# A change to a kernel

A Trainium2 kernel in raw Bass. Each change is traced through the code before it is run; then its result is given, and at the end why.

## The inputs

The reference program's inputs, by name, type and shape:

~~~text
x: float32 [625, 512]
src: int32 [10625]
dst: int32 [10625]
edge_type_3: int32 [10625]
node_type_3: int32 [625]
L0_gnn_W_rel: float32 [3, 512, 512]
L0_gnn_b_rel: float32 [3, 512]
L0_gnn_W_self: float32 [3, 512, 512]
L0_gnn_b_self: float32 [3, 512]
L0_mix_Wqkv: float32 [1536, 512]
L0_mix_temperature: float32 [8, 1, 1]
L0_mix_Wproj: float32 [512, 512]
L0_mix_bproj: float32 [512]
L0_ffn_switch_w: float32 [16, 512]
L0_ffn_switch_b: float32 [16]
L0_ffn_expert_w: float32 [16, 512, 512]
L0_ffn_expert_b: float32 [16, 512]
~~~

## The kernel

This version passes the check below. Parts that the changes do not touch are left out, as marked.

~~~python
import concourse.bass as bass
from concourse import mybir
from contextlib import ExitStack
def gps_layer_kernel(
    nc: bass.Bass,
    x: bass.AP,
    src: bass.AP,
    dst: bass.AP,
    edge_type: bass.AP,
    node_type: bass.AP,
    W_rel: bass.AP,
    b_rel: bass.AP,
# ... lines 13 to 23 left out
):
    F32, F16, I32, U32 = mybir.dt.float32, mybir.dt.float16, mybir.dt.int32, mybir.dt.uint32
# ... lines 26 to 28 left out
    P = 128
    N, D = x.shape
    NE = src.shape[0]
    R = W_rel.shape[0]
    NTY = W_self.shape[0]
    H = temperature.shape[0]
    DH = D // H
    EX = switch_w.shape[0]
    CAP = int(1.2 * N / EX)
    NT = (N + P - 1) // P
    TAIL = N - (NT - 1) * P
    NP = NT * P
    KC = D // P
    HP = D // P
    EPS = 1e-5
    WS = 256.0
    RS = 1.0 / WS
    WIN = 32
# ... lines 47 to 49 left out
    GE = J * P
    NG = -(-NE // GE)
    NG += NG % 2
    EPAD = NG * GE
    EC = 85
    EP = NE // EC
    assert EP * EC == NE and EP <= P and NE + GE <= EPAD
    NOKEY = 5000.0
# ... lines 58 to 64 stand in the diff
            return ctx.enter_context(nc.sbuf_tensor(name, shape, dt))
        def sem(name):
            return ctx.enter_context(nc.semaphore(name))
        NSTAGE, NSPLIT = 3, 4
        x_sb = sb("x_sb", [P, NT, D], F32)
        xs = sb("xs", [P, NT, D], F32)
# ... lines 71 to 75 left out
        early = sb("early", [P, 12288], F32)
        k_sb = early[:, 0:2560].rearrange("p (t d) -> p t d", t=NT)
        v_sb = early[:, 2560:5120].rearrange("p (t d) -> p t d", t=NT)
        q_sb = early[:, 5120:7680].rearrange("p (t d) -> p t d", t=NT)
        qnT = early[:, 7680:10240].rearrange("p (g n) -> p g n", g=HP)
        projT = early[:, 10240:12288].rearrange("p (g n) -> p g n", g=HP)
# ... lines 82 to 112 stand in the diff
        sel_row = sb("sel_row", [P, NTY + 1, P], F16)
        brow = sb("brow", [P, D], F32)
# ... lines 115 to 128 left out
        stats = sb("stats", [P, NT, 6], F32)
        mv = sb("mv", [P, NT, 2], F32)
        sd = sb("sd", [P, 4, NT], F32)
        den = sb("den", [P, 2, NT, H], F32)
# ... lines 133 to 145 stand in the diff
            return [("turn", m, kc) for kc in range(KC)]
        def directs(m):
# ... lines 148 to 150 left out
        def weave(main, between):
            done, mixed = 0, []
            for i, task in enumerate(main):
                upto = -(-len(between) * (i + 1) // len(main))
                mixed += [task] + between[done:upto]
                done = upto
# ... lines 157 to 166 stand in the diff
        TASKS += [("p", g) for g in range(HP)]
        TASKS += weave(tiles("y"), directs("s0"))
# ... lines 169 to 183 stand in the diff
                self.filled, self.act, self.dve = sem(name + "_filled"), sem(name + "_act"), sem(name + "_dve")
            def add(self, task, readers):
                self.first[task] = len(self.readers)
                self.readers.append(readers)
            def bank(self, task):
                return self.banks[self.first[task] % len(self.banks)]
            def count(self, u, reader):
                return sum(reader in r for r in self.readers[:u + 1])
            def wait_filled(self, eng, task):
                eng.wait_ge(self.filled, self.first[task] + 1)
            def wait_act(self, eng, task):
                eng.wait_ge(self.act, self.count(self.first[task], "A"))
            def wait_free(self, eng, task):
                u = self.first[task] - len(self.banks)
                if u >= 0:
                    self.wait_use(eng, u)
            def wait_emptied(self, eng, task):
                self.wait_use(eng, self.first[task])
            def wait_use(self, eng, u):
                if "D" in self.readers[u]:
                    eng.wait_ge(self.dve, self.count(u, "D"))
                else:
                    eng.wait_ge(self.act, self.count(u, "A"))
        tr, mr = Ring(tbank, "turn"), Ring(mbank, "prod")
        MM_READERS = {"k": "A", "q": "A", "v": "D", "r": "AD", "s": "D"}
        for task in TASKS:
# ... lines 210 to 223 stand in the diff
                for t in range(NT):
                    for r in range(NTY):
# ... lines 226 to 229 left out
        place = [(whi[i][:], wlo[i][:]) for i in range(NSPLIT)]
        def kdn(ap):
            return ap.rearrange("p (k n) -> p k n", k=KC)
        for o in (8192, 10240):
            place.append((kdn(early[:, o:o + 1024].bitcast(F16)), kdn(early[:, o + 1024:o + 2048].bitcast(F16))))
# ... lines 235 to 247 stand in the diff
            return ("self", NT - 1, int(m[1])) if m[0] == "s" else ("mm", m, NT - 1)
        BEFORE = {}
# ... lines 250 to 256 left out
        s_const = sem("constants")
        s_edge = sem("edges_in")
        s_step = sem("dve_step")
        s_mv = sem("variance_ready")
        s_sd = sem("deviation_ready")
# ... lines 262 to 272 left out
        s_gk = sem("group_keys_in")
        s_oh = sem("onehots_ready")
# ... lines 275 to 280 stand in the diff
        s_cum = sem("positions_ready")
# ... lines 282 to 297 stand in the diff
        def stage_of(m):
            return stage[MATS.index(m) % NSTAGE]
        def wait_stage(eng, m):
            i = MATS.index(m)
            eng.wait_ge(s_w[i % NSTAGE], 16 * (i // NSTAGE + 1))
# ... lines 303 to 306 left out
        def wait_split(eng, m):
            if ("turn", m, KC - 1) in tr.first:
                tr.wait_emptied(eng, ("turn", m, KC - 1))
            else:
                eng.wait_ge(s_dlo, DIRECT.index(("direct", m, 1)) + 1)
# ... lines 312 to 320 stand in the diff
                if t == NT - 1:
                    sp.wait_ge(s_const, 2)
                sp.dma_start(x_sb[0:rows(t), t, :], x[t * P:t * P + rows(t), :]).then_inc(s_x[t], 16)
# ... lines 324 to 330 left out
            for i, m in enumerate(MATS):
                if i >= NSTAGE:
                    old = MATS[i - NSTAGE]
                    if ("turn", old, KC - 1) in tr.first:
                        tr.wait_filled(sp, ("turn", old, KC - 1))
                    else:
                        sp.wait_ge(s_dlo, DIRECT.index(("direct", old, 1)) + 1)
# ... lines 338 to 346 stand in the diff
            def link(ins):
                steps[0] += 1
                ins.then_inc(s_pool, 1)
                pool.wait_ge(s_pool, steps[0])
            link(nc.gpsimd.memset(ident[:], 0.0))
            nc.gpsimd.affine_select(out=ident[:], in_=ident[:], compare_op=ALU.not_equal, fill=1.0, base=0,
                                    pattern=[[-1, P]], channel_multiplier=1).then_inc(s_const, 1)
            nc.gpsimd.memset(x_sb[:, NT - 1, :], 0.0).then_inc(s_const, 1)
# ... lines 355 to 373 left out
            pool.dma_start(swb[:], switch_b.unsqueeze(0).to_broadcast([P, EX])).then_inc(s_par, 16)
# ... lines 375 to 377 left out
            nc.gpsimd.affine_select(out=sel_rel[:], in_=sel_rel[:], compare_op=ALU.not_equal, fill=WS,
                                    base=-(N - (NT - 1) * P), pattern=[[-1000, R], [1, P]], channel_multiplier=1000)
            nc.gpsimd.affine_select(out=sel_row[:, 0:NTY, :], in_=sel_row[:, 0:NTY, :], compare_op=ALU.not_equal,
                                    fill=WS, base=-R, pattern=[[-1, NTY], [0, P]], channel_multiplier=1)
            nc.gpsimd.affine_select(out=sel_row[:, NTY, :], in_=sel_row[:, NTY, :], compare_op=ALU.not_equal,
# ... lines 383 to 391 stand in the diff
            pool.dma_start(key_dram[1, 0:NE].rearrange(flat, c=EC), ef[0:EP, 3, :]).then_inc(s_kst, 16)
            for k in range(2):
                pool.dma_start(key_dram[k:k + 1, NE:EPAD], padk).then_inc(s_kst, 16)
# ... lines 395 to 399 left out
            with pool.Fori(0, NW) as w:
                start = pool.value_load(limi[0:1, bass.ds(w, 1)], min_val=0, max_val=NE)
# ... lines 402 to 442 stand in the diff
                tr.wait_free(pe, task)
                for i, chunk in enumerate(chunks):
                    last = nc.tensor.transpose(tr.bank(task)[:, i, :], chunk, ident[:])
                last.then_inc(tr.filled, 1)
            def row_chunks(rows_of):
                return [rows_of[:, kc * P:(kc + 1) * P] for kc in range(KC)]
# ... lines 449 to 469 left out
            def self_product(t, r):
                u = mr.first[("self", 0, r)]
                pe.wait_ge(mr.dve, t * NTY + mr.count(u - 3, "D"))
                split_product(mr.bank(("self", 0, r))[:], f"s{r}", bass.ds(t * P, P), sel_row[:, r, :])\
                    .then_inc(mr.filled, 1)
            pe.wait_ge(s_const, 1)
            for task in TASKS:
# ... lines 477 to 497 left out
                elif kind == "kv":
                    mr.wait_free(pe, task)
                    mr.wait_emptied(pe, ("mm", "k", NT - 1))
                    mr.wait_emptied(pe, ("mm", "v", NT - 1))
                    for g in range(HP):
                        c = slice(g * P, (g + 1) * P)
                        for t in range(NT):
                            last = nc.tensor.matmul(mr.bank(task)[:, c], v_sb[:, t, c], k_sb[:, t, c],
                                                    start=(t == 0), stop=(t == NT - 1))
                    last.then_inc(mr.filled, 1)
# ... lines 508 to 517 stand in the diff
                    if i == 0:
                        pe.wait_ge(s_cnt, 1)
                        nc.tensor.matmul(abank[0][:, 0:NW], onesf[:], cnt[:], start=True, stop=True)\
                            .then_inc(s_cntp, 1)
                elif kind == "p":
                    if i == 0:
                        mr.wait_emptied(pe, ("kv",))
                        tr.wait_emptied(pe, ("turn", "p", KC - 1))
# ... lines 526 to 528 left out
                elif kind == "y":
# ... lines 530 to 536 left out
                    for part in (brow_hi, brow_lo):
                        last = nc.tensor.matmul(mr.bank(task)[:], sel_row[:, NTY, :], part[:],
                                                start=False, stop=False, skip_group_check=True)
                    last.then_inc(mr.filled, 1)
                elif kind == "ab":
                    for r in range(NTY):
                        wait_split(pe, f"s{r}")
                    pe.wait_ge(s_lim, 1)
                    ordered = pe.value_load(limi[0:1, NW:NW + 1], min_val=0, max_val=1)
# ... lines 546 to 556 stand in the diff
                                pe.wait_ge(s_abf, pair * 2 + b + 1)
                                for o in range(2):
# ... lines 559 to 567 left out
                elif kind == "sw":
                    tr.wait_free(pe, task)
                    for kc in range(KC):
                        last = nc.tensor.transpose(tr.bank(task)[:, 0, kc * EX:(kc + 1) * EX],
# ... lines 572 to 587 stand in the diff
                elif kind == "lo":
                    tr.wait_emptied(pe, ("lx", i))
                    for kc in range(KC):
                        last = nc.tensor.matmul(abank[0][:, i * EX:(i + 1) * EX], xfT[:, i % 2, kc, :],
# ... lines 592 to 597 stand in the diff
                            last = nc.tensor.matmul(abank[1][:, t * EX:(t + 1) * EX],
# ... lines 599 to 615 stand in the diff
        @block.scalar
        def _(act):
            def flat(bank):
                return bank[:].rearrange("p k n -> p (k n)")
            act.wait_ge(s_mv, 1)
# ... lines 621 to 631 stand in the diff
                    bank = tr.bank(task)
                    if kind == "turn" and task[1] == "p":
                        ins = nc.scalar.activation(projT[:, i, :], flat(bank), ACT.Copy)
                    elif kind == "turn":
                        ins = nc.scalar.activation(hi_of(task[1])[:, i, :], flat(bank), ACT.Copy, scale=WS)
                    elif kind == "x":
                        ins = nc.scalar.activation(xhi[:, :, i * P:(i + 1) * P], bank[:], ACT.Copy)
                    elif kind == "qt":
                        ins = nc.scalar.activation(qnT[:, :, i * P:(i + 1) * P], bank[:], ACT.Copy)
# ... lines 641 to 653 stand in the diff
                        wait_place(act, m)
                        wait_stage(act, m)
# ... lines 656 to 658 left out
                elif kind == "bias":
                    act.wait_ge(s_par, 9 * 16)
                    nc.scalar.activation(brow_hi[:], brow[:], ACT.Copy, scale=WS).then_inc(s_bhi, 1)
                elif kind == "mm" and task[1][0] in "kqr":
                    m = task[1]
                    mr.wait_filled(act, task)
                    if m[0] == "r":
                        nc.scalar.activation(xr[:, 0, int(m[1]) * NT + i, :], mr.bank(task)[:], ACT.Copy,
                                             scale=RS).then_inc(mr.act, 1)
                    else:
                        nc.scalar.activation((k_sb if m == "k" else q_sb)[:, i, :], mr.bank(task)[:], ACT.Relu,
                                             scale=RS * RS).then_inc(mr.act, 1)
                elif kind == "ks":
                    mr.wait_filled(act, task)
                    nc.scalar.activation(ksumB, mr.bank(task)[:], ACT.Copy).then_inc(mr.act, 1)
                elif kind == "p":
                    mr.wait_filled(act, task)
# ... lines 676 to 682 stand in the diff
                        v = abank[b][:, 0:NT * R * WIN].rearrange("p (s r d) -> p s r d", s=NT, r=R)
                        nc.scalar.activation(counts[:, :, :, bass.ds(w * WIN, WIN)], v, ACT.Copy)\
# ... lines 685 to 692 left out
                    with act.Else():
                        with act.Fori(0, NW // 2) as pair:
# ... lines 695 to 703 stand in the diff
                elif kind == "ex" and i == KC - 1:
                    e, u = task[1], ("ex", task[1])
                    if e >= 2:
                        mr.wait_emptied(act, ("ex", e - 2))
# ... lines 708 to 716 stand in the diff
            def link(ins):
                steps[0] += 1
                ins.then_inc(s_step, 1)
                dve.wait_ge(s_step, steps[0])
            V = nc.vector
            def deviation(c, n):
                link(V.reciprocal(sd[:, 2, c:c + n], sd[:, 1, c:c + n]))
                link(V.tensor_tensor(sd[:, 2, c:c + n], sd[:, 2, c:c + n], sd[:, 0, c:c + n], ALU.mult))
                link(V.tensor_tensor(sd[:, 2, c:c + n], sd[:, 2, c:c + n], sd[:, 1, c:c + n], ALU.add))
                link(V.reciprocal(sd[:, 3, c:c + n], sd[:, 2, c:c + n]))
# ... lines 727 to 790 left out
            for task in TASKS:
# ... lines 792 to 851 left out
                elif kind == "ab":
# ... lines 853 to 867 left out
                    with dve.Else():
                        with dve.Fori(0, NW) as w:
                            with dve.Fori(0, NG // 2) as gp:
                                for o in range(2):
                                    dve.wait_ge(s_ohf, w * NG + gp * 2 + o + 1)
                                    kg = gkeys[:, :, bass.ds(gp * 2 + o, 1), :]
                                    onehots(o, w, kg[:, 0], kg[:, 1].rearrange("p w j -> p j w"))
# ... lines 875 to 897 stand in the diff
                                         abank[0][:, 0:NT * EX].rearrange("p (t e) -> p t e", t=NT),
                                         swb[:].unsqueeze(1).to_broadcast([P, NT, EX]), ALU.add))
# ... lines 900 to 905 left out
                    V.tensor_tensor(oh16[:], ie, rt[:, 2, :].unsqueeze(2).to_broadcast([P, NT, EX]),
                                    ALU.is_equal).then_inc(s_oh16, 1)
                    V.tensor_tensor(lg[:, 2, :, :], lg[:, 0, :, :], top, ALU.subtract).then_inc(s_exd, 1)
                elif kind == "route":
# ... lines 910 to 914 left out
                    link(V.tensor_scalar(rt[:, 4, :], rt[:, 3, :], float(CAP), None, ALU.is_lt))
                    link(V.tensor_scalar(rt[:, 5, :], rt[:, 2, :], float(EX), None, ALU.add))
# ... lines 917 to 960 stand in the diff
def kernel(**inputs):
    import numpy as _np
# ... lines 963 to 967 left out
    for name in _INS:
        a = _np.ascontiguousarray(inputs[name])
        arrays[f"in_{name}_dram"] = a
        args.append(nc.dram_tensor(f"in_{name}_dram", a.shape, _mybir.dt.from_np(a.dtype), kind="ExternalInput").ap())
    shape = inputs['x'].shape
    args.append(nc.dram_tensor("out_0_dram", shape, _mybir.dt.float32, kind="ExternalOutput").ap())
# ... lines 974 to 976 left out
~~~

## The check

Each version is built for the chip and then run in the instruction-level simulator with its race detector on. The run must end, and the outputs must be finite and agree with the reference within bounds. A version can fail by a data race, a semaphore race, a deadlock, NaN or inf, wrong values, a read of memory that it has not written, or a refusal by the build. The simulator fills memory that was never written with NaN and refuses most reads of bytes that still belong to an earlier tile. The race detector takes semaphore waits and drains, with what follows from them, as order. Queue order serves between TensorE's matmuls and transposes, except in the row-tile case below; on another engine it does not order a compute instruction's write after an earlier compute instruction's read, whatever the distance. It also counts as data races, when nothing orders them, two engines on one PSUM bank and 32-partition quadrant, reads included; two matmuls from different row tiles of one tiling mode into one bank and quadrant; and two Pool instructions in which different Q7 cores both read or both write the same 16 partitions, the cores being counted from each operand's start partition. A wait on an engine's compute instruction covers its earlier compute instructions. Most reads of SBUF or PSUM bytes last written under another tensor's name are refused, padding included.

## Change 1, to the kernel above

~~~diff
--- before.py
+++ after.py
@@ -58,7 +58,9 @@
     CS = 48
     HALF = 64
     NBT = EX // 2
-    OOB = 100000.0
+    EH = EX // 2
+    assert CAP <= CS and EH * CS <= D
+    OOB = 100000
     ctx = ExitStack()
     with ctx:
         def sb(name, shape, dt):
@@ -82,31 +84,30 @@
         onehot_s = early[:, 0:3200].bitcast(F16).rearrange("p (b j n) -> p b j n", b=2, j=J)
         onehot_d = early[:, 3200:3680].bitcast(F16).rearrange("p (b j r d) -> p b j r d", b=2, j=J, r=R)
         bias_tok = early[:, 0:2560].rearrange("p (t d) -> p t d", t=NT)
-        gath = early[:, 2560:5120].rearrange("p (t d) -> p t d", t=NT)
+        xf = early[:, 2560:5120].bitcast(F16).rearrange("p (h t d) -> p h t d", h=2, t=NT)
         xfT = early[:, 5120:6144].rearrange("p (b k n) -> p b k n", b=2, k=KC)
         ylow = early[:, 6144:7168].rearrange("p (b d) -> p b d", b=2)
         yexp = early[:, 7168:8192].rearrange("p (b d) -> p b d", b=2)
         prod = xs[:, 0:2, :]
         Pm = xs[:, 0:HP, :]
         xr = sb("xr", [P, 2, R * NT, D], F16)
-        buf_sb = xr[:].rearrange("p h t d -> p (h t d)")[:, 0:NBT * D * 2].bitcast(F32)\
-            .rearrange("p (i d) -> p i d", i=NBT)
+        slot_of = xr[:].rearrange("p h t d -> p (h t d)")[:, 0:NT * EX * CS].rearrange("p (t s) -> p t s", t=NT)
         at_sb = sb("at_sb", [P, R * NT, NP], F16)
         bT = at_sb[:].rearrange("p t n -> p (t n)")[:, 0:KC * EX * P]\
             .rearrange("p (k e c) -> p k e c", k=KC, e=EX)
         attnT = sb("attnT", [P, HP, P], F32)
         ksumB = xs[:, NT - 1, :]
+        k_sum = xs[:, NT - 2, :]
         pre = at_sb[:].rearrange("p t n -> p (t n)").bitcast(F32)
-        zero = pre[:, 0:D]
-        edges = pre[:, D:D + 4 * EC].bitcast(I32).rearrange("p (a c) -> p a c", a=4)
-        ef = pre[:, D + 4 * EC:D + 8 * EC].rearrange("p (a c) -> p a c", a=4)
-        cmp = pre[:, D + 8 * EC:D + 10 * EC].rearrange("p (a c) -> p a c", a=2)
-        padk = pre[0:1, D + 10 * EC:D + 10 * EC + EPAD - NE]
+        edges = pre[:, 0:4 * EC].bitcast(I32).rearrange("p (a c) -> p a c", a=4)
+        ef = pre[:, 4 * EC:8 * EC].rearrange("p (a c) -> p a c", a=4)
+        cmp = pre[:, 8 * EC:10 * EC].rearrange("p (a c) -> p a c", a=2)
+        padk = pre[0:1, 10 * EC:10 * EC + EPAD - NE]
         ident = sb("ident", [P, P], F32)
         onesf = sb("onesf", [P, P], F32)
         ones16 = sb("ones16", [P, P], F16)
         tri16 = sb("tri16", [P, P], F16)
-        iota_s = sb("iota_s", [P, NP], F16)
+        iota_s = sb("iota_s", [P, EX * CS], F16)
         iota_d = sb("iota_d", [P, R, NP], F16)
         iota_e = sb("iota_e", [P, EX], F32)
         sel_rel = sb("sel_rel", [P, R, P], F16)
@@ -133,13 +134,15 @@
         lg = sb("lg", [P, 4, NT, EX], F32)
         oh16 = sb("oh16", [P, NT, EX], F16)
         rt = sb("rt", [P, 12, NT], F32)
-        slots = sb("slots", [P, 3, NT], I32)
+        slots = sb("slots", [P, 2, NT], I32)
+        token = sb("token", [P, NT, 2], F32)
+        owner = sb("owner", [P, NBT, 2], F32)
+        nobody = sb("nobody", [P, NBT, 2], I32)
         tbank = [ctx.enter_context(nc.psum_tensor(f"tbank{i}", [P, KC, P], F32)) for i in range(3)]
         mbank = [ctx.enter_context(nc.psum_tensor(f"mbank{i}", [P, D], F32)) for i in range(3)]
         abank = [ctx.enter_context(nc.psum_tensor(f"abank{i}", [P, D], F32)) for i in range(2)]
         key_dram = nc.dram_tensor("key_scratch", (2, EPAD), F32, kind="Internal").ap()
-        buf_dram = nc.dram_tensor("buf_scratch", (EX * CS, D), F32, kind="Internal").ap()
-        y_dram = nc.dram_tensor("y_scratch", (EX * CS, D), F32, kind="Internal").ap()
+        owner_dram = nc.dram_tensor("owner_scratch", (NBT * P, 2), F32, kind="Internal").ap()
         EXPERTS = [f"e{e}" for e in range(EX)]
         MATS = ["k", "v", "q", "r0", "p", "r1", "r2", "s0", "s1", "s2"] + EXPERTS
         def turns(m):
@@ -157,10 +160,10 @@
             return mixed
         def expert(e):
             return [("ex", e, kc) for kc in range(KC)]
-        AHEAD = 8
+        AHEAD = 9
         TASKS = turns("k") + tiles("x") + weave(tiles("mm", "k"), turns("v"))
         TASKS += weave(tiles("mm", "v"), turns("q") + [("bias",)])
-        TASKS += [("kv",), ("ks",)]
+        TASKS += [("ks",), ("kv",)]
         TASKS += weave(tiles("mm", "q"), directs("r0") + [("edge",)] + turns("p"))
         TASKS += weave(tiles("mm", "r0"), directs("r1") + tiles("den"))
         TASKS += weave(tiles("mm", "r1"), directs("r2") + tiles("qt") + [("lim",)])
@@ -169,15 +172,29 @@
         TASKS += weave(tiles("mm", "r2"), directs("s1") + directs("s2") + turns("e0") + [("sw",)] + turns("e1"))
         TASKS += turns("e2")
         TASKS += [("ab",)]
-        TASKS += [("agg", 0)] + turns("e3") + [("agg", 1), ("lx", 0)] + turns("e4") + [("agg", 2), ("lo", 0), ("lx", 1)]
-        TASKS += turns("e5")[0:3] + [("agg", 3), ("lo", 1), ("lx", 2)] + turns("e5")[3:4] + turns("e6")[0:2]
-        TASKS += [("agg", 4), ("lo", 2), ("lx", 3)] + turns("e6")[2:4] + [("lo", 3)] + turns("e7")[0:2] + [("lx", 4)]
-        TASKS += [("lo", 4), ("cum",)] + turns("e7")[2:4] + [("route",)]
-        TASKS += [("bt", 0)]
+        AGGPARTS = 5
+        between = [[t] for t in turns("e3") + turns("e4") + turns("e5") + turns("e6")]
+        for t in range(NT):
+            for part in range(AGGPARTS):
+                TASKS += [("agg", t, part)]
+                if part >= 1 and between:
+                    TASKS += between.pop(0)
+                if part == 2 and t >= 1:
+                    TASKS += [("lx", t - 1)]
+                if part == 3 and t >= 1:
+                    TASKS += [("lo", t - 1)]
+        TASKS += turns("e7") + [("lx", NT - 1), ("lo", NT - 1), ("cum",)] + turns("e8") + [("route",)]
+        def dispatch(half):
+            return [("dp", half, part, kc) for kc in range(KC) for part in range(2)]
+        TASKS += dispatch(0)
+        beside = dispatch(1)
         for e in range(EX):
-            if e % 2 == 0 and e // 2 + 1 < NBT:
-                TASKS += [("bt", e // 2 + 1)]
-            TASKS += weave(expert(e), turns(f"e{e + AHEAD}") if e + AHEAD < EX else [])
+            other = turns(f"e{e - 1 + AHEAD}") if 1 <= e <= EX - AHEAD else []
+            if e < 4:
+                other = other + beside[2 * e:2 * e + 2]
+            TASKS += weave(expert(e), other)
+            if 1 <= e <= NT:
+                TASKS += [("base", e - 1)]
         class Ring:
             def __init__(self, banks, name):
                 self.banks, self.readers, self.first = banks, [], {}
@@ -210,14 +227,18 @@
             kind = task[0]
             if kind == "turn":
                 tr.add(task, "A" if task[1] == "p" else "AD")
-            elif kind in ("x", "bt"):
+            elif kind == "x":
                 tr.add(task, "AD")
+            elif kind == "dp":
+                tr.add(task, "D" if task[2] else "A")
             elif kind in ("qt", "sw", "lx"):
                 tr.add(task, "A")
             elif kind == "mm":
                 mr.add(task, MM_READERS[task[1][0]])
-            elif kind in ("kv", "y", "agg"):
+            elif kind in ("kv", "y"):
                 mr.add(task, "D")
+            elif kind == "agg" and task[2] == AGGPARTS - 1:
+                mr.add(("agg", task[1]), "D")
             elif kind in ("ks", "p"):
                 mr.add(task, "A")
             elif kind == "ab":
@@ -235,13 +256,15 @@
         place.append((kdn(xhi[:].rearrange("p k n -> p (k n)")[:, 0:KC * D]),
                       kdn(xlo[:].rearrange("p k n -> p (k n)")[:, 0:KC * D])))
         xr_flat = xr[:].rearrange("p h t d -> p (h t d)")
-        behind = NBT * D * 2
-        place.append((kdn(xr_flat[:, behind:behind + KC * D]), kdn(xr_flat[:, behind + KC * D:behind + 2 * KC * D])))
+        for i in range(2):
+            o = NT * EX * CS + i * 2 * KC * D
+            place.append((kdn(xr_flat[:, o:o + KC * D]), kdn(xr_flat[:, o + KC * D:o + 2 * KC * D])))
         PLACE = {"k": 0, "v": 1, "q": 2, "r0": 3, "r1": 0, "r2": 1, "s0": 2, "s1": 3, "s2": 4,
-                 "e0": 5, "e1": 0, "e2": 1, "e3": 2, "e4": 3, "e5": 4, "e6": 6, "e7": 7}
+                 "e0": 5, "e1": 0, "e2": 1, "e3": 2, "e4": 3, "e5": 4, "e6": 6, "e7": 7, "e8": 8}
         for e in range(AHEAD, EX):
             PLACE[f"e{e}"] = PLACE[f"e{e - AHEAD}"]
-        FREED = {4: ("y", NT - 1), 5: ("y", NT - 1), 6: ("self", NT - 1, NTY - 1), 7: ("agg", NT - 1)}
+        FREED = {4: ("y", NT - 1), 5: ("y", NT - 1), 6: ("self", NT - 1, NTY - 1), 7: ("agg", NT - 1),
+                 8: ("agg", NT - 1)}
         def last_use(m):
             if m[0] == "e":
                 return ("ex", int(m[1:]))
@@ -275,6 +298,7 @@
         s_ohf = sem("onehots_free")
         s_ab = sem("window_summed")
         s_abf = sem("window_bank_free")
+        s_ksum = sem("keys_summed")
         s_qn = sem("queries_scaled")
         s_lgp = sem("logits_ready")
         s_oh16 = sem("routes_ready")
@@ -282,16 +306,18 @@
         s_exd = sem("logits_shifted")
         s_exp = sem("exp_ready")
         s_slot = sem("slots_ready")
-        s_zero = sem("buffers_zeroed")
-        s_scat = sem("tokens_scattered")
-        s_buf = sem("buffers_in")
+        s_xhi = sem("tokens_hi")
+        s_xlo = sem("tokens_lo")
+        s_sel = sem("slot_onehots_ready")
+        s_init = sem("owners_cleared")
+        s_scat = sem("owners_scattered")
+        s_own = sem("owners_in")
         s_bt = sem("token_bias_in")
-        s_yst = [sem(f"expert_out{i}") for i in range(2)]
-        s_g = sem("tokens_gathered")
-        s_fin = sem("result_ready")
+        s_base = sem("base_ready")
+        s_add = sem("results_added")
+        s_scaled = sem("results_scaled")
         s_out = sem("stored")
         s_pool = sem("pool_step")
-        N_CONST = 6
         block = ctx.enter_context(nc.Block())
         def rows(t):
             return TAIL if t == NT - 1 else P
@@ -312,9 +338,11 @@
         def wait_place(eng, m):
             if BEFORE[m] is not None:
                 mr.wait_filled(eng, BEFORE[m])
-        def store_expert(eng, e):
-            mr.wait_emptied(eng, ("ex", e))
-            eng.dma_start(y_dram[e * CS:(e + 1) * CS, :], yexp[0:CS, e % 2, :]).then_inc(s_yst[e % 2], 16)
+        def slots_in(task):
+            return tr.bank(task)[:].rearrange("p k n -> p (k n)")[:, 0:EH * CS]
+        def dispatched(task):
+            _, half, part, kc = task
+            return bT[:, kc, half * EH:(half + 1) * EH, part * HALF:part * HALF + CS]
         @block.sync
         def _(sp):
             for t in range(NT):
@@ -338,9 +366,10 @@
                 sp.dma_start(stage_of(m)[:], source[m].rearrange("(k p) n -> p k n", p=P))\
                   .then_inc(s_w[i % NSTAGE], 16)
             for t in range(NT):
-                sp.wait_ge(s_fin, t + 1)
-                sp.dma_start(out[t * P:t * P + rows(t), :], gath[0:rows(t), t, :]).then_inc(s_out, 16)
+                sp.wait_ge(s_base, t + 1)
+                sp.dma_start(out[t * P:t * P + rows(t), :], x_sb[0:rows(t), t, :]).then_inc(s_out, 16)
             sp.wait_ge(s_out, 16 * NT)
+            sp.wait_ge(s_add, 16 * NBT)
         @block.gpsimd
         def _(pool):
             steps = [0]
@@ -383,9 +412,18 @@
                                     fill=RS, base=-R - NTY, pattern=[[0, P]], channel_multiplier=1)
             nc.gpsimd.memset(attnT[:], 0.0)
             nc.gpsimd.memset(onesf[:], 1.0).then_inc(s_const, 1)
-            nc.gpsimd.iota(iota_s[:], [[1, NP]], base=0, channel_multiplier=0, allow_small_or_imprecise_dtypes=True)
+            nc.gpsimd.iota(iota_s[:], [[1, EX * CS]], base=0, channel_multiplier=0, allow_small_or_imprecise_dtypes=True)
             nc.gpsimd.iota(iota_d[:], [[NP, R], [1, NP]], base=0, channel_multiplier=0,
                            allow_small_or_imprecise_dtypes=True).then_inc(s_const, 1)
+            for t in range(1, NT):
+                mr.wait_emptied(pool, ("mm", "k", t))
+                link(nc.gpsimd.tensor_tensor(k_sum, k_sb[:, 0, :] if t == 1 else k_sum, k_sb[:, t, :], ALU.add))
+            pool.sem_inc(s_ksum, 1)
+            nc.gpsimd.iota(iota_e[:], [[1, EX]], base=-EX, channel_multiplier=0,
+                           allow_small_or_imprecise_dtypes=True)
+            link(nc.gpsimd.memset(ones16[:], 1.0))
+            nc.gpsimd.affine_select(out=tri16[:], in_=ones16[:], compare_op=ALU.is_gt, fill=0.0, base=0,
+                                    pattern=[[1, P]], channel_multiplier=-1).then_inc(s_const, 1)
             link(nc.gpsimd.memset(padk, NOKEY))
             pool.wait_ge(s_ekey, 1)
             pool.dma_start(key_dram[0, 0:NE].rearrange(flat, c=EC), ef[0:EP, 0, :]).then_inc(s_kst, 16)
@@ -402,41 +440,38 @@
                 pool.dma_start(wkeys[:, bass.ds(w, 1), :, :].rearrange("p w k j -> p (w k) j"),
                                key_dram[:, bass.ds(start, GE)].rearrange("k (p j) -> p k j", j=J))\
                     .then_inc(s_wk, 16)
-            nc.gpsimd.iota(iota_e[:], [[1, EX]], base=-EX, channel_multiplier=0,
-                           allow_small_or_imprecise_dtypes=True)
-            link(nc.gpsimd.memset(ones16[:], 1.0))
-            nc.gpsimd.affine_select(out=tri16[:], in_=ones16[:], compare_op=ALU.is_gt, fill=0.0, base=0,
-                                    pattern=[[1, P]], channel_multiplier=-1)
-            nc.gpsimd.memset(zero, 0.0).then_inc(s_const, 1)
-            pool.wait_ge(s_const, 5)
-            for i in range(EX * CS // P):
-                pool.dma_start(buf_dram[i * P:(i + 1) * P, :], zero).then_inc(s_zero, 16)
-            mr.wait_emptied(pool, ("agg", NT - 1))
-            nc.gpsimd.memset(buf_sb[:], 0.0).then_inc(s_const, 1)
-            pool.wait_ge(s_zero, 16 * (EX * CS // P))
+            nc.gpsimd.memset(nobody[:], OOB).then_inc(s_const, 1)
+            nc.gpsimd.iota(token[:, :, 0].bitcast(I32), [[P, NT]], base=0, channel_multiplier=1)\
+                .then_inc(s_const, 1)
+            pool.wait_ge(s_const, 7)
+            pool.dma_start(owner_dram.rearrange("(i p) c -> p i c", p=P), nobody[:].bitcast(F32))\
+                .then_inc(s_init, 16)
+            pool.wait_ge(s_init, 16)
             pool.wait_ge(s_slot, 1)
             for t in range(NT):
                 n = rows(t)
-                pool.indirect_dma_start(buf_dram, bass.IndirectOffsetOnAxis(ap=slots[0:n, 0, t:t + 1].bitcast(U32), axis=0),
-                                        xs[0:n, t, :], None, bounds_check=EX * CS - 1, oob_is_err=False)\
+                pool.indirect_dma_start(bias_tok[0:n, t, :], None, expert_b,
+                                        bass.IndirectOffsetOnAxis(ap=slots[0:n, 1, t:t + 1].bitcast(U32), axis=0),
+                                        bounds_check=EX - 1, oob_is_err=False).then_inc(s_bt, 16)
+            for t in range(NT):
+                n = rows(t)
+                pool.indirect_dma_start(owner_dram, bass.IndirectOffsetOnAxis(ap=slots[0:n, 0, t:t + 1].bitcast(U32), axis=0),
+                                        token[0:n, t, :], None, bounds_check=NBT * P - 1, oob_is_err=False)\
                     .then_inc(s_scat, 16)
             pool.wait_ge(s_scat, 16 * NT)
-            pool.wait_ge(s_const, N_CONST)
-            bv = buf_dram.rearrange("(i two c) d -> two c i d", two=2, c=CS)
-            for h in range(2):
-                pool.dma_start(buf_sb[h * HALF:h * HALF + CS, :, :], bv[h]).then_inc(s_buf, 16)
-            for t in range(NT):
-                n = rows(t)
-                pool.indirect_dma_start(bias_tok[0:n, t, :], None, expert_b,
-                                        bass.IndirectOffsetOnAxis(ap=slots[0:n, 2, t:t + 1].bitcast(U32), axis=0),
-                                        bounds_check=EX - 1, oob_is_err=False).then_inc(s_bt, 16)
-            for i in range(2):
-                pool.wait_ge(s_yst[i], 16 * EX // 2)
-            for t in range(NT):
-                n = rows(t)
-                pool.indirect_dma_start(gath[0:n, t, :], None, y_dram,
-                                        bass.IndirectOffsetOnAxis(ap=slots[0:n, 1, t:t + 1].bitcast(U32), axis=0),
-                                        bounds_check=EX * CS - 1, oob_is_err=False).then_inc(s_g, 16)
+            pool.dma_start(owner[:], owner_dram.rearrange("(i p) c -> p i c", p=P)).then_inc(s_own, 16)
+            pool.wait_ge(s_own, 16)
+            for i in range(NBT):
+                mr.wait_emptied(pool, ("ex", 2 * i + 1))
+                mine = yexp[0:HALF + CS, i % 2, :]
+                nc.gpsimd.tensor_scalar(mine, mine, owner[0:HALF + CS, i, 1:2], None, ALU.mult)\
+                    .then_inc(s_scaled, 1)
+                if i == 0:
+                    pool.wait_ge(s_out, 16 * NT)
+                pool.wait_ge(s_scaled, i + 1)
+                pool.indirect_dma_start(out, bass.IndirectOffsetOnAxis(
+                    ap=owner[0:HALF + CS, i, 0:1].bitcast(U32), axis=0), mine, None, bounds_check=N - 1,
+                    oob_is_err=False, compute_op=ALU.add).then_inc(s_add, 16)
         @block.tensor
         def _(pe):
             def turn(task, chunks):
@@ -508,10 +543,9 @@
                 elif kind == "ks":
                     pe.wait_ge(s_const, 3)
                     mr.wait_free(pe, task)
-                    for t in range(NT):
-                        last = nc.tensor.matmul(mr.bank(task)[:], onesf[:], k_sb[:, t, :],
-                                                start=(t == 0), stop=(t == NT - 1))
-                    last.then_inc(mr.filled, 1)
+                    pe.wait_ge(s_ksum, 1)
+                    nc.tensor.matmul(mr.bank(task)[:], onesf[:], k_sum, start=True, stop=True)\
+                        .then_inc(mr.filled, 1)
                 elif kind == "qt":
                     pe.wait_ge(s_qn, i + 1)
                     turn(task, row_chunks(q_sb[:, i, :]))
@@ -546,11 +580,11 @@
                     with pe.If(ordered > 0):
                         with pe.Fori(0, NT) as t:
                             for i in range(WT):
+                                if i < NTY:
+                                    self_product(t, i)
                                 pe.wait_ge(s_abf, t * WT + i + 1)
                                 pe.wait_ge(s_oh, t * WT + i + 1)
                                 window(abank[i % 2], i % 2, True).then_inc(s_ohf, 1)
-                                if i < NTY:
-                                    self_product(t, i)
                     with pe.Else():
                         with pe.Fori(0, NW // 2) as pair:
                             for b in range(2):
@@ -572,16 +606,19 @@
                                                    sw_sb[:, kc * P:(kc + 1) * P], ident[0:EX, 0:EX])
                     last.then_inc(tr.filled, 1)
                 elif kind == "agg":
-                    if i == 0:
+                    u, t, count = task[0:2], task[1], R * NT // AGGPARTS
+                    if t == 0 and i == 0:
                         mr.wait_emptied(pe, ("mm", f"r{R - 1}", NT - 1))
                         pe.wait_ge(s_abf, NW + 2)
-                    mr.wait_free(pe, task)
-                    for n in range(R * NT):
+                    if i == 0:
+                        mr.wait_free(pe, u)
+                    for n in range(i * count, (i + 1) * count):
                         for part in range(2):
-                            last = nc.tensor.matmul(mr.bank(task)[:], at_sb[:, n, i * P:(i + 1) * P],
+                            last = nc.tensor.matmul(mr.bank(u)[:], at_sb[:, n, t * P:(t + 1) * P],
                                                     xr[:, part, n, :], start=(n == 0 and part == 0),
                                                     stop=(n == R * NT - 1 and part == 1))
-                    last.then_inc(mr.filled, 1)
+                    if i == AGGPARTS - 1:
+                        last.then_inc(mr.filled, 1)
                 elif kind == "lx":
                     pe.wait_ge(s_ln, NT + i + 1)
                     turn(task, row_chunks(xs[:, i, :]))
@@ -592,6 +629,7 @@
                                                 swT[:, kc, :], start=(kc == 0), stop=(kc == KC - 1))
                     last.then_inc(s_lgp, 1)
                 elif kind == "cum":
+                    pe.wait_ge(s_const, 5)
                     pe.wait_ge(s_oh16, 1)
                     for t in range(NT):
                         for o in range(t + 1):
@@ -599,17 +637,27 @@
                                                     tri16[:] if o == t else ones16[:], oh16[:, o, :],
                                                     start=(o == 0), stop=(o == t))
                     last.then_inc(s_cum, 1)
-                elif kind == "bt":
-                    pe.wait_ge(s_buf, 32)
-                    turn(task, row_chunks(buf_sb[:, i, :]))
+                elif kind == "dp":
+                    _, half, part, kc = task
+                    pe.wait_ge(s_xlo if part else s_xhi, NT)
+                    pe.wait_ge(s_sel, NT)
+                    tr.wait_free(pe, task)
+                    for t in range(NT):
+                        n = rows(t)
+                        last = nc.tensor.matmul(slots_in(task), xf[0:n, part, t, kc * P:(kc + 1) * P],
+                                                slot_of[0:n, t, half * EH * CS:(half + 1) * EH * CS],
+                                                start=(t == 0), stop=(t == NT - 1))
+                    last.then_inc(tr.filled, 1)
                 elif kind == "ex":
                     e, u = task[1], ("ex", task[1])
                     if i == 0:
-                        tr.wait_emptied(pe, ("bt", e // 2))
+                        if e % EH == 0:
+                            for part in range(2):
+                                tr.wait_emptied(pe, ("dp", e // EH, part, KC - 1))
                         wait_split(pe, f"e{e}")
                         mr.wait_free(pe, u)
                     for n, w in enumerate((hi_of(f"e{e}"), lo_of(f"e{e}"))):
-                        last = nc.tensor.matmul(mr.bank(u)[:], bT[:, i, e, :], w[:, i, :],
+                        last = nc.tensor.matmul(mr.bank(u)[0:HALF + CS, :], bT[:, i, e, 0:HALF + CS], w[:, i, :],
                                                 start=(i == 0 and n == 0), stop=(i == KC - 1 and n == 1))
                     if i == KC - 1:
                         last.then_inc(mr.filled, 1)
@@ -621,11 +669,9 @@
             nc.scalar.activation(sd[:, 1, :], sd[:, 0, :], ACT.Sqrt).then_inc(s_sd, 1)
             for task in TASKS:
                 kind, i = task[0], task[-1]
-                if kind in ("turn", "x", "qt", "sw", "lx", "bt"):
+                if kind in ("turn", "x", "qt", "sw", "lx"):
                     if kind == "turn" and i == 0 and task[1] != "p":
                         wait_place(act, task[1])
-                    if kind == "bt" and i == 0:
-                        mr.wait_emptied(act, ("agg", NT - 1))
                     if kind == "lx" and i >= 2:
                         act.wait_ge(s_lgp, i - 1)
                     tr.wait_filled(act, task)
@@ -641,13 +687,17 @@
                     elif kind == "sw":
                         ins = nc.scalar.activation(swT[:].rearrange("p k e -> p (k e)"), bank[:, 0, 0:KC * EX],
                                                    ACT.Copy)
-                    elif kind == "lx":
+                    else:
                         ins = nc.scalar.activation(xfT[:, i % 2, :, :], bank[:], ACT.Copy)
-                    else:
-                        ins = nc.scalar.activation(bT[:, :, 2 * i:2 * i + 2, 0:HALF],
-                                                   bank[:].rearrange("p k (e c) -> p k e c", e=2),
-                                                   ACT.Copy, scale=WS)
                     ins.then_inc(tr.act, 1)
+                    if kind == "lx":
+                        nc.scalar.activation(xf[:, 0, i, :], xs[:, i, :], ACT.Copy, scale=WS).then_inc(s_xhi, 1)
+                elif kind == "dp" and task[2] == 0:
+                    if task[1:] == (0, 0, 0):
+                        mr.wait_emptied(act, ("agg", NT - 1))
+                    tr.wait_filled(act, task)
+                    nc.scalar.activation(dispatched(task), slots_in(task).rearrange("p (e c) -> p e c", e=EH),
+                                         ACT.Copy).then_inc(tr.act, 1)
                 elif kind == "direct":
                     m = task[1]
                     if i == 0:
@@ -676,7 +726,6 @@
                     nc.scalar.activation(Pm[:, i, :], mr.bank(task)[:], ACT.Copy).then_inc(mr.act, 1)
                 elif kind == "ab":
                     act.sem_inc(s_abf, 2)
-                    act.wait_ge(s_zero, 16 * (EX * CS // P))
                     act.wait_ge(s_kst, 64)
                     counts = at_sb[:].rearrange("p (r s) n -> p s r n", s=NT)
                     def empty_window(w, b):
@@ -695,9 +744,10 @@
                             for b in range(2):
                                 act.wait_ge(s_ohf, (pair * 2 + b + 1) * NG + 2)
                                 empty_window(pair * 2 + b, b)
-                elif kind == "agg":
-                    act.wait_ge(s_mv, i + 2)
-                    nc.scalar.activation(sd[:, 1, i:i + 1], sd[:, 0, i:i + 1], ACT.Sqrt).then_inc(s_sd, 1)
+                elif kind == "agg" and i == AGGPARTS - 1:
+                    t = task[1]
+                    act.wait_ge(s_mv, t + 2)
+                    nc.scalar.activation(sd[:, 1, t:t + 1], sd[:, 0, t:t + 1], ACT.Sqrt).then_inc(s_sd, 1)
                 elif kind == "route":
                     act.wait_ge(s_exd, 1)
                     nc.scalar.activation(lg[:, 3, :, :], lg[:, 2, :, :], ACT.Exp).then_inc(s_exp, 1)
@@ -708,9 +758,6 @@
                     mr.wait_filled(act, u)
                     nc.scalar.activation(ylow[0:CS, e % 2, :], mr.bank(u)[HALF:HALF + CS, :], ACT.Copy,
                                          scale=RS * RS).then_inc(mr.act, 1)
-                    if e >= 1:
-                        store_expert(act, e - 1)
-            store_expert(act, EX - 1)
         @block.vector
         def _(dve):
             steps = [0]
@@ -875,23 +922,28 @@
                         with dve.Fori(0, NT) as t:
                             for r in range(NTY):
                                 self_term(t, r)
-                elif kind == "agg":
-                    if i == 0:
+                elif kind == "agg" and i == AGGPARTS - 1:
+                    u, t = task[0:2], task[1]
+                    if t == 0:
                         mr.wait_emptied(dve, ("self", NT - 1, NTY - 1))
-                    mr.wait_filled(dve, task)
-                    V.scalar_tensor_tensor(out=xs[:, i, :], in0=mr.bank(task)[:], scalar=RS, in1=xs[:, i, :],
+                    mr.wait_filled(dve, u)
+                    V.scalar_tensor_tensor(out=xs[:, t, :], in0=mr.bank(u)[:], scalar=RS, in1=xs[:, t, :],
                                            op0=ALU.mult, op1=ALU.add).then_inc(mr.dve, 1)
-                    mr.wait_emptied(dve, task)
-                    link(V.scalar_tensor_tensor(out=x_sb[:, i, :], in0=xs[:, i, :], scalar=0.0,
-                                                in1=x_sb[:, i, :], op0=ALU.max, op1=ALU.add))
-                    link(V.bn_stats(stats[:, i, :], x_sb[:, i, :]))
-                    link(V.bn_aggr(mv[:, i, :], stats[:, i, :]))
-                    V.tensor_scalar(sd[:, 0, i:i + 1], mv[:, i, 1:2], EPS, None, ALU.add).then_inc(s_mv, 1)
-                    dve.wait_ge(s_sd, i + 2)
-                    deviation(i, 1)
-                    link(V.tensor_scalar(sd[:, 3, i:i + 1], sd[:, 3, i:i + 1], 2.0, None, ALU.mult))
-                    V.tensor_scalar(xs[:, i, :], x_sb[:, i, :], mv[:, i, 0:1], sd[:, 3, i:i + 1],
+                    mr.wait_emptied(dve, u)
+                    link(V.scalar_tensor_tensor(out=x_sb[:, t, :], in0=xs[:, t, :], scalar=0.0,
+                                                in1=x_sb[:, t, :], op0=ALU.max, op1=ALU.add))
+                    link(V.bn_stats(stats[:, t, :], x_sb[:, t, :]))
+                    link(V.bn_aggr(mv[:, t, :], stats[:, t, :]))
+                    V.tensor_scalar(sd[:, 0, t:t + 1], mv[:, t, 1:2], EPS, None, ALU.add).then_inc(s_mv, 1)
+                    dve.wait_ge(s_sd, t + 2)
+                    deviation(t, 1)
+                    link(V.tensor_scalar(sd[:, 3, t:t + 1], sd[:, 3, t:t + 1], 2.0, None, ALU.mult))
+                    V.tensor_scalar(xs[:, t, :], x_sb[:, t, :], mv[:, t, 0:1], sd[:, 3, t:t + 1],
                                     ALU.subtract, ALU.mult).then_inc(s_ln, 1)
+                elif kind == "lx":
+                    dve.wait_ge(s_xhi, i + 1)
+                    V.scalar_tensor_tensor(out=xf[:, 1, i, :], in0=xs[:, i, :], scalar=WS, in1=xf[:, 0, i, :],
+                                           op0=ALU.mult, op1=ALU.subtract).then_inc(s_xlo, 1)
                 elif kind == "cum":
                     dve.wait_ge(s_lgp, NT)
                     link(V.tensor_tensor(lg[:, 0, :, :],
@@ -917,44 +969,44 @@
                     link(V.tensor_scalar(rt[:, 6, :], rt[:, 3, :], float(CAP - 1), None, ALU.min))
                     link(V.scalar_tensor_tensor(out=rt[:, 7, :], in0=rt[:, 5, :], scalar=float(CS),
                                                 in1=rt[:, 6, :], op0=ALU.mult, op1=ALU.add))
-                    link(V.tensor_scalar(rt[:, 8, :], rt[:, 4, :], -OOB, OOB, ALU.mult, ALU.add))
+                    link(V.tensor_scalar(rt[:, 8, :], rt[:, 4, :], -float(OOB), float(OOB), ALU.mult, ALU.add))
                     link(V.tensor_tensor(rt[:, 9, :], rt[:, 8, :], rt[:, 7, :], ALU.add))
-                    V.tensor_copy(slots[:, 1, :], rt[:, 7, :])
-                    V.tensor_copy(slots[:, 2, :], rt[:, 5, :])
-                    V.tensor_copy(slots[:, 0, :], rt[:, 9, :]).then_inc(s_slot, 1)
+                    mr.wait_emptied(dve, ("agg", NT - 1))
+                    for t in range(NT):
+                        V.tensor_scalar(slot_of[:, t, :], iota_s[:], rt[:, 9, t:t + 1], None, ALU.is_equal)\
+                            .then_inc(s_sel, 1)
                     dve.wait_ge(s_exp, 1)
                     link(V.tensor_reduce(rt[:, 10, :], lg[:, 3, :, :], AX.X, ALU.add))
                     link(V.reciprocal(rt[:, 11, :], rt[:, 10, :]))
+                    dve.wait_ge(s_const, 7)
+                    V.tensor_copy(token[:, :, 1], rt[:, 11, :])
+                    link(V.scalar_tensor_tensor(out=rt[:, 7, :], in0=rt[:, 5, :], scalar=float(HALF),
+                                                in1=rt[:, 6, :], op0=ALU.mult, op1=ALU.add))
+                    V.tensor_copy(slots[:, 1, :], rt[:, 5, :])
+                    V.tensor_tensor(slots[:, 0, :], rt[:, 7, :], rt[:, 8, :], ALU.add).then_inc(s_slot, 1)
                     link(V.tensor_tensor(rt[:, 0, :], rt[:, 11, :], rt[:, 4, :], ALU.mult))
                     link(V.tensor_tensor(rt[:, 1, :], rt[:, 11, :], rt[:, 0, :], ALU.subtract))
-                    for t in range(NT):
-                        link(V.scalar_tensor_tensor(out=x_sb[:, t, :], in0=xs[:, t, :], scalar=rt[:, 1, t:t + 1],
-                                                    in1=x_sb[:, t, :], op0=ALU.mult, op1=ALU.add))
-                elif kind == "bt":
-                    tr.wait_act(dve, task)
-                    for h in range(2):
-                        last = V.scalar_tensor_tensor(
-                            out=bT[:, :, 2 * i + h, HALF:P], in0=tr.bank(task)[:, :, h * HALF:(h + 1) * HALF],
-                            scalar=WS, in1=bT[:, :, 2 * i + h, 0:HALF], op0=ALU.mult, op1=ALU.subtract)
-                    last.then_inc(tr.dve, 1)
+                elif kind == "dp" and task[2] == 1:
+                    tr.wait_filled(dve, task)
+                    V.tensor_copy(dispatched(task), slots_in(task).rearrange("p (e c) -> p e c", e=EH))\
+                        .then_inc(tr.dve, 1)
+                elif kind == "base":
+                    link(V.scalar_tensor_tensor(out=x_sb[:, i, :], in0=xs[:, i, :], scalar=rt[:, 1, i:i + 1],
+                                                in1=x_sb[:, i, :], op0=ALU.mult, op1=ALU.add))
+                    if i == 0:
+                        dve.wait_ge(s_bt, 16 * NT)
+                    n = rows(i)
+                    V.scalar_tensor_tensor(out=x_sb[0:n, i, :], in0=bias_tok[0:n, i, :], scalar=rt[0:n, 0, i:i + 1],
+                                           in1=x_sb[0:n, i, :], op0=ALU.mult, op1=ALU.add).then_inc(s_base, 1)
                 elif kind == "ex" and i == KC - 1:
                     e, u = task[1], ("ex", task[1])
-                    if e >= 2:
-                        dve.wait_ge(s_yst[e % 2], 16 * (e // 2))
+                    at = (e % 2) * HALF
+                    if e % 2 == 0 and e >= 4:
+                        dve.wait_ge(s_add, 16 * (e // 2 - 1))
                     mr.wait_act(dve, u)
-                    V.scalar_tensor_tensor(out=yexp[0:CS, e % 2, :], in0=mr.bank(u)[0:CS, :], scalar=RS * RS,
-                                           in1=ylow[0:CS, e % 2, :], op0=ALU.mult, op1=ALU.add)\
+                    V.scalar_tensor_tensor(out=yexp[at:at + CS, e // 2 % 2, :], in0=mr.bank(u)[0:CS, :],
+                                           scalar=RS * RS, in1=ylow[0:CS, e % 2, :], op0=ALU.mult, op1=ALU.add)\
                         .then_inc(mr.dve, 1)
-            dve.wait_ge(s_bt, 16 * NT)
-            for t in range(NT):
-                n = rows(t)
-                link(V.scalar_tensor_tensor(out=x_sb[0:n, t, :], in0=bias_tok[0:n, t, :], scalar=rt[0:n, 0, t:t + 1],
-                                            in1=x_sb[0:n, t, :], op0=ALU.mult, op1=ALU.add))
-            dve.wait_ge(s_g, 16 * NT)
-            for t in range(NT):
-                n = rows(t)
-                V.scalar_tensor_tensor(out=gath[0:n, t, :], in0=gath[0:n, t, :], scalar=rt[0:n, 0, t:t + 1],
-                                       in1=x_sb[0:n, t, :], op0=ALU.mult, op1=ALU.add).then_inc(s_fin, 1)
 _INS = ['x', 'src', 'dst', 'edge_type_3', 'node_type_3', 'L0_gnn_W_rel', 'L0_gnn_b_rel', 'L0_gnn_W_self',
         'L0_gnn_b_self', 'L0_mix_Wqkv', 'L0_mix_temperature', 'L0_mix_Wproj', 'L0_mix_bproj', 'L0_ffn_switch_w',
         'L0_ffn_switch_b', 'L0_ffn_expert_w', 'L0_ffn_expert_b']
~~~

### Trace

1. Diff in order.
- OOB becomes the int 100000; EH and an assert are added.
- `gath` gives way to `xf` (early 2560:5120) and `buf_sb` to `slot_of` in xr. `k_sum` is xs[:, NT-2]. `zero` goes and the `pre` views move down. `iota_s` is EX*CS wide.
- slots shrinks; token, owner, nobody and owner_dram are new.
- AHEAD is 9. ks comes before kv, agg is split in five parts, and `dp` and `base` tasks are added.
- Ring entries change for dp and agg; places 7 and 8 sit in xr.
- New semaphores: s_ksum, s_xhi, s_xlo, s_sel, s_init, s_own, s_base, s_add, s_scaled.
- SP stores x_sb on s_base. Pool sums k, scatters owners, scales yexp and scatter-adds into `out`.
- PE, Act and DVE follow; `self_product` moves before `window`.

2. Sizes. k_sb's 2560 floats with D=512 give NT=5, NP=640, KC=4. CAP<=48 with N above 512, EX*CS a multiple of 128 as the old zeroing loop wants, and the new assert's EH*CS<=D give EX=16, EH=8, NBT=8, EX*CS=768. Place 7 is 3840:7936 and place 8 is 7936:12032, so both fit. EH*CS=384 floats fit one bank. bT takes 8192 of at_sb's 9600.

3. Does wider `iota_s` break `onehots`? Its slices are in left-out lines, so nothing is concluded. The values 0..767 are exact in fp16.

4. k_sum. Pool waits `mr.wait_emptied(pool, ("mm", "k", t))` for t=1..4, each add linked, then `sem_inc(s_ksum, 1)`. PE's ks waits for s_ksum. xs[:, 3] becomes Pm's last slice only when Act handles ("p", 3), whose fill comes from PE after ks. Ordered on the printed lines.

5. Constants. s_const increments are ident, x_sb, onesf, iota_d, tri16, nobody, token: seven, matching `wait_ge(s_const, 7)`. Removing Act's s_zero wait drops an order for iota_e and tri16. PE's cum now waits for 5. For iota_e, link(memset ones16) makes Pool wait before the key DMAs, and Act's s_kst 64 carries that on. The zero source in at_sb no longer exists, so its WAR wait is not needed.

6. xf. It overlaps the one-hots at early 2560:3680. Act writes it after `tr.wait_filled` of lx, which PE reaches after the windows of ab; PE's semaphore covers its earlier matmuls. DVE's low half waits for s_xhi. lx(t-1) stands at part 2 of agg t, after agg t-1's last part, so s_ln can be met.

7. Dispatch. slot_of is written after agg 4 is emptied, s_sel reaches 5, and PE waits for NT. Act guards bT's first write with agg NT-1; DVE has passed agg NT-1 itself. bT columns 48..63 keep finite window counts and reach PSUM rows 48..63, which no reader takes.

8. Places. e9 reuses e0's place. Its turns run beside expert 1, after ("ex", 0); the last, e15, runs beside expert 7. No cycle there.

9. Owners. Slot = expert*64+position, so pair i has its even expert on partitions 0..47 and its odd on 64..111. Rows 48..63 of yexp hold old q_sb/qnT values, written under `early`; their owner index is 100000 and is dropped by the bounds check. Their multiplier is a tiny denormal, not NaN. s_init, s_slot, s_scat and s_own are waited at their totals.

10. Question: can yexp be reused in time? DVE at expert e, even and at least 4, runs `dve.wait_ge(s_add, 16 * (e // 2 - 1))`. At e=4 that is s_add >= 16. The only increments are on Pool's scatter-adds into `out`, so the first must complete.

11. What does that first scatter-add need? Pool at i=0 waits for ("ex", 1), scales, then runs `pool.wait_ge(s_out, 16 * NT)`, 80, before issuing the DMA. s_out grows by 16 for each SP store, and store t waits `s_base, t + 1`. So 80 needs s_base=5.

12. Who raises s_base? DVE's base tasks, in TASKS order. `if 1 <= e <= NT: TASKS += [("base", e - 1)]` puts base 0 after expert 1, base 1 after expert 2, base 2 after expert 3, base 3 after expert 4, base 4 after expert 5. By hand:
- e=0: writes yexp.
- e=1: writes yexp, then base 0; s_base=1 once s_bt reaches 80.
- e=2, base 1: s_base=2.
- e=3, base 2: s_base=3.
- e=4, kc=3: DVE waits for s_add >= 16.

SP has issued stores 0, 1 and 2, so s_out stops at 48. Pool sits at s_out >= 80 with pair 0 unsent, and s_add is 0. Bases 3 and 4 lie behind DVE's wait in its own stream. The cycle is DVE -> Pool -> SP -> DVE.

13. Could another increment break it? SP's stores are the printed source of s_out, and no other engine handles "base". The wait is unconditional, and no timing opens it.

14. Had it moved on, s_add would carry another doubt: pair 1's DMA can be in flight with pair 0's when a wait for 16 is evaluated, and the Trainium skill's page on DMA says two DMAs in flight on one semaphore can mix their counts. Pair 1 is never issued here, since Pool stops at i=0.

15. The moved `self_product(t, i)` waits for DVE's term of tile t-1 on that bank. The ordered DVE branch is left out; PE windows of earlier tiles are already issued, so no cycle shows in the printed lines.

16. Ranking. The stop at expert 4 is certain on every schedule; the s_add mixing lies behind it; the `iota_s` width is an unseen line. Forecast: the run should hang, with DVE at s_add, Pool at s_out and SP at s_base.

Verdict before the run: it deadlocks (chance of passing: 3 in 100).

### Result

The version deadlocked.

~~~text
DeadlockException: Deadlock detected!
simulate(): machine quiescent with 18 timeline(s) still parked — deadlock:
  Core 0: PL waits for SP, SP waits for DVE, DVE waits for PL.
  The program has branches, so an instruction said to be still to come may never run.
  Core 0: PL is stuck at I-263 (EventSemaphore, just before kernel.py:472): stored (Sem154) is 48 and must be >= 80. SP I-114 (DMACopy, kernel.py:370) would add 16, but SP is stuck at it; 1 more instruction would add to it.
  Core 0: SP is stuck at I-114 (DMACopy, kernel.py:370): base_ready (Sem151) is 3 and must be >= 4. DVE I-3959 (TensorScalarPtr, kernel.py:999) would add 1, but comes 4 instructions after I-3953, where DVE is stuck; 1 more instruction would add 
~~~

## Trying a fix

Step 12 found it: Pool lacks `stored` 80 at 48, SP lacks `base_ready` 4 at 3; the cut message leaves DVE's wait unnamed. All bases must precede expert 4. Step 14's hazard also needs mending: pair `i` must wait for `s_add` to reach `16 * i`.

~~~diff
--- before.py
+++ after.py
@@ -194,6 +194,6 @@
                 other = other + beside[2 * e:2 * e + 2]
             TASKS += weave(expert(e), other)
-            if 1 <= e <= NT:
-                TASKS += [("base", e - 1)]
+            if 1 <= e <= 3:
+                TASKS += [("base", t) for t in range(2 * e - 2, min(2 * e, NT))]
         class Ring:
             def __init__(self, banks, name):
@@ -469,4 +469,6 @@
                 if i == 0:
                     pool.wait_ge(s_out, 16 * NT)
+                else:
+                    pool.wait_ge(s_add, 16 * i)
                 pool.wait_ge(s_scaled, i + 1)
                 pool.indirect_dma_start(out, bass.IndirectOffsetOnAxis(
~~~

Bases 0 and 1 follow expert 1, 2 and 3 follow expert 2, and 4 follows expert 3, so `s_base` reaches 5 before DVE's first `s_add` wait. Each later scatter-add is ordered after the earlier pairs, which orders its increments too. Pair 0 needs only expert 1 and the stores, so no new cycle shows. The scatter-add stage has not yet run, so wrong values or a race there remain possible. Chance of passing: 77 in 100.

The patched version passed the check.

The run confirms that no cycle or reported race remains with both hunks in; no chip ran this version. Placing the bases earlier cures the deadlock. The added wait for `16 * i` guards the count, but also keeps each scatter-add until the previous one has landed: the overlap of two pairs is given up. By the code, one semaphore per yexp slot would keep the counts apart without that wait. No run tested either hunk alone.

## Why change 1 failed

Rule, from the code: a wait blocks every later instruction of its engine's stream, so an instruction that the awaited event itself needs may not stand behind it.

Before the change the DVE's wait in the expert loop was on `s_yst`, raised by `store_expert`, whose DMA into y_dram needed no result tile; the tiles for `out` were finished after all experts.

A chip would hang too: the waits are unconditional semaphore waits, and the Trainium skill's page on debugging hangs lists an unsatisfiable set of waits among the causes.

The trace in hindsight. Step 12 decided it; the message prints its 48 for `stored` and 3 for `base_ready`, while the value of `s_add` rests on the code. The result bears out step 13: nothing else raised `stored`.

Step 14's doubt was never reached in the failing version, so its harm there is not run. By the code, pair 1's increment is ordered after neither pair 0's increments nor DVE's wait for 16, which makes it a race. In the patched version Pool waits for the earlier pairs' full count first, so a later increment is ordered after the counted ones.

Steps 3 and 15 touched left-out lines and drew no fault from them.

To carry over. When a change interleaves a per-tile task with a loop that also waits on a downstream DMA, count how many of those tasks precede the first such wait, and compare with the total the downstream engine demands before it issues that DMA.
